# A change to a kernel

A Trainium2 kernel in Tile. Each change is traced through the code before it is run; then its result is given, and at the end why.

## The inputs

The reference program's inputs, by name, type and shape:

~~~text
x: float32 [64, 256, 256]
ctx_768: float32 [64, 77, 192]
L0_xattn_Wq: float32 [256, 512]
L0_xattn_Wk: float32 [192, 512]
L0_xattn_Wv: float32 [192, 512]
L0_xattn_Wo: float32 [512, 256]
L0_xattn_bo: float32 [256]
L0_ffn_sim_matrix: float32 [256, 16]
L0_ffn_gates: float32 [16]
L0_ffn_q_proj: float32 [16, 256, 64]
L0_ffn_k_proj: float32 [16, 256, 64]
L0_ffn_v_proj: float32 [16, 256, 64]
L0_ffn_o_proj: float32 [16, 64, 256]
~~~

## The kernel

This version passes the check below.

~~~python
from contextlib import ExitStack
import concourse.bass as bass
import concourse.tile as tile
from concourse import mybir
from concourse._compat import with_exitstack
from concourse.masks import make_identity
F32 = mybir.dt.float32
AF = mybir.ActivationFunctionType
ALU = mybir.AluOpType
AX = mybir.AxisListType
PSUM = bass.MemoryType.PSUM
P = 128
NB = 64
T = 256
NT = T // P
D = 256
NC = 77
DC = 192
CH = 96
H = 8
HP = H // 2
DH = 64
INNER = H * DH
E = 16
W3 = 3 * DH
GB = 4
SCALE = DH ** -0.5
EPS = 1e-5
TINY = 1e-12
MASKED = -1e30
PAD = -1e30
TAKEN = -2e30
@with_exitstack
def tile_xattn_ffn(
    ctx: ExitStack,
    tc: tile.TileContext,
    x: bass.AP,
    ctxT: bass.AP,
    wq: bass.AP,
    wk: bass.AP,
    wv: bass.AP,
    wo: bass.AP,
    bo: bass.AP,
    sim: bass.AP,
    gates: bass.AP,
    wqkv: bass.AP,
    wout: bass.AP,
    out: bass.AP,
):
    nc = tc.nc
    nb = x.shape[0]
    cpool = ctx.enter_context(tc.tile_pool(name="cpool", bufs=1))
    io = ctx.enter_context(tc.tile_pool(name="io", bufs=3))
    wk_p = ctx.enter_context(tc.tile_pool(name="wk", bufs=2))
    st_p = ctx.enter_context(tc.tile_pool(name="st", bufs=4))
    ps_p = ctx.enter_context(tc.tile_pool(name="ps", bufs=5, space=PSUM))
    pq_p = ctx.enter_context(tc.tile_pool(name="pq", bufs=3, space=PSUM))
    def bank(name):
        return ps_p.tile([P, 512], F32, tag="ps", name=name)
    xs = {}
    cts = {}
    def load_x(b):
        xs[b] = io.tile([P, NT, D], F32, tag="x", name=f"x_{b}", bufs=4)
        nc.sync.dma_start(xs[b], x[b].rearrange("(t p) d -> p t d", p=P))
    def load_ctx(g):
        n = min(GB, nb - g * GB) * NC
        cts[g] = io.tile([CH, 2, GB * NC], F32, tag="ct", name=f"ct_{g}", bufs=2)
        nc.sync.dma_start(
            cts[g][:, :, :n],
            ctxT[:, g * GB * NC : g * GB * NC + n].rearrange("(cc p) n -> p cc n", p=CH),
        )
    load_x(0)
    load_ctx(0)
    wk_sb = cpool.tile([CH, 2, INNER], F32, name="wk_sb")
    nc.sync.dma_start(wk_sb, wk.rearrange("(cc p) f -> p cc f", p=CH))
    wq_sb = cpool.tile([P, 2, INNER], F32, name="wq_sb")
    nc.sync.dma_start(wq_sb, wq.rearrange("(cc p) f -> p cc f", p=P))
    wv_sb = cpool.tile([CH, 2, INNER], F32, name="wv_sb")
    nc.sync.dma_start(wv_sb, wv.rearrange("(cc p) f -> p cc f", p=CH))
    bo_sb = cpool.tile([P, D], F32, name="bo_sb")
    nc.sync.dma_start(bo_sb, bo.rearrange("(o f) -> o f", o=1).broadcast_to([P, D]))
    gates_sb = cpool.tile([P, E], F32, name="gates_sb")
    nc.sync.dma_start(gates_sb, gates.rearrange("(o f) -> o f", o=1).broadcast_to([P, E]))
    sim_sb = cpool.tile([P, 2, E], F32, name="sim_sb")
    nc.sync.dma_start(sim_sb, sim.rearrange("(cc p) e -> p cc e", p=P))
    wo_sb = cpool.tile([P, HP, D], F32, name="wo_sb")
    nc.sync.dma_start(wo_sb, wo.rearrange("(j p) f -> p j f", p=P))
    wqkv_sb = cpool.tile([P, 2, E, W3], F32, name="wqkv_sb")
    nc.sync.dma_start(
        wqkv_sb.rearrange("p cc e d -> p cc (e d)"), wqkv.rearrange("(cc p) f -> p cc f", p=P)
    )
    wout_sb = cpool.tile([P, E // 2, D], F32, name="wout_sb")
    nc.sync.dma_start(wout_sb, wout.rearrange("(j p) f -> p j f", p=P))
    ident = cpool.tile([P, P], F32, name="ident")
    make_identity(nc, ident)
    mask = cpool.tile([P, 3, P], F32, name="mask")
    nc.gpsimd.memset(mask, 0.0)
    for blk in (0, 2):
        nc.gpsimd.affine_select(
            out=mask[:, blk, :],
            in_=mask[:, blk, :],
            compare_op=ALU.is_ge,
            fill=MASKED,
            base=0,
            pattern=[[-1, P]],
            channel_multiplier=1,
        )
    ones = cpool.tile([P, P], F32, name="ones")
    nc.gpsimd.memset(ones, 1.0)
    expo = cpool.tile([P, 2, NT], F32, name="expo")
    nc.gpsimd.memset(expo[:, 0, :], -0.5)
    nc.gpsimd.memset(expo[:, 1, :], 0.5)
    half = cpool.tile([P, E], F32, name="half")
    nc.gpsimd.memset(half, 0.5)
    lpad = []
    picks = []
    for k in range(2):
        lp = cpool.tile([P, NT, E + 8], F32, name=f"lpad_{k}")
        nc.gpsimd.memset(lp, PAD)
        lpad.append(lp)
        pk = cpool.tile([P, NT, 8], F32, name=f"picks_{k}")
        nc.gpsimd.memset(pk, PAD)
        picks.append(pk)
    sig = cpool.tile([P, E], F32, name="sig")
    nc.scalar.activation(sig, gates_sb, AF.Tanh, scale=0.5)
    nc.vector.tensor_scalar(sig, sig, 0.5, 0.5, op0=ALU.mult, op1=ALU.add)
    simn = cpool.tile([P, 2, E], F32, name="simn")
    def prepare_sim():
        sq = wk_p.tile([P, 2, E], F32, tag="simsq", name="simsq", bufs=1)
        nc.vector.tensor_tensor(sq, sim_sb, sim_sb, ALU.mult)
        ps = bank("ps_sim")
        for cc in range(2):
            nc.tensor.matmul(ps[:, :E], ones, sq[:, cc, :], start=cc == 0, stop=cc == 1)
        nrm = wk_p.tile([P, E], F32, tag="simn", name="simnrm", bufs=1)
        nc.vector.tensor_copy(nrm, ps[:, :E])
        root = wk_p.tile([P, E], F32, tag="simr", name="simroot", bufs=1)
        nc.gpsimd.tensor_tensor(root, nrm, half, ALU.pow)
        inv = wk_p.tile([P, E], F32, tag="simi", name="siminv", bufs=1)
        nc.vector.tensor_scalar(inv, root, TINY, None, op0=ALU.max)
        nc.vector.reciprocal(inv, inv)
        for cc in range(2):
            nc.vector.tensor_tensor(simn[:, cc, :], sim_sb[:, cc, :], inv, ALU.mult)
    def layernorm(src, tag, b, with_norm):
        stats = st_p.tile([P, NT, 6], F32, tag=f"bs{tag}", name=f"bs{tag}_{b}")
        mv = st_p.tile([P, NT, 2], F32, tag=f"mv{tag}", name=f"mv{tag}_{b}")
        for t in range(NT):
            nc.vector.bn_stats(stats[:, t, :], src[:, t, :])
            nc.vector.bn_aggr(mv[:, t, :], stats[:, t, :])
        base = st_p.tile([P, 2, NT], F32, tag=f"ba{tag}", name=f"ba{tag}_{b}")
        root = st_p.tile([P, 2, NT], F32, tag=f"ro{tag}", name=f"ro{tag}_{b}")
        k = 2 if with_norm else 1
        nc.vector.tensor_scalar(base[:, 0, :], mv[:, :, 1], EPS, None, op0=ALU.add)
        if with_norm:
            nc.vector.tensor_scalar(
                base[:, 1, :], mv[:, :, 1], float(D), 0.0, op0=ALU.mult, op1=ALU.max
            )
        nc.gpsimd.tensor_tensor(root[:, :k, :], base[:, :k, :], expo[:, :k, :], ALU.pow)
        y = wk_p.tile([P, NT, D], F32, tag=f"ln{tag}", name=f"ln{tag}_{b}")
        for t in range(NT):
            nc.vector.tensor_scalar(
                y[:, t, :],
                src[:, t, :],
                mv[:, t, 0:1],
                root[:, 0, t : t + 1],
                op0=ALU.subtract,
                op1=ALU.mult,
            )
        rn = None
        if with_norm:
            rn = st_p.tile([P, NT], F32, tag=f"rn{tag}", name=f"rn{tag}_{b}")
            nc.vector.tensor_tensor(rn, root[:, 0, :], root[:, 1, :], ALU.mult)
            nc.vector.tensor_scalar(rn, rn, TINY, None, op0=ALU.max)
            nc.vector.reciprocal(rn, rn)
        return y, rn
    def transposed(y, tag, b):
        ps = bank(f"pt{tag}_{b}")
        psv = ps.rearrange("p (c n) -> p c n", c=2)
        for c in range(2):
            for t in range(NT):
                nc.tensor.transpose(
                    psv[:, c, t * P : (t + 1) * P], y[:, t, c * P : (c + 1) * P], ident
                )
        yT = wk_p.tile([P, 2, T], F32, tag=f"T{tag}", name=f"T{tag}_{b}")
        nc.scalar.copy(yT.rearrange("p c n -> p (c n)"), ps)
        return yT
    kts = {}
    def project_k(g):
        n = min(GB, nb - g * GB) * NC
        kt = wk_p.tile([P, HP, GB * NC], F32, tag="kT", name=f"kT_{g}")
        for j in range(HP):
            ps = bank(f"pk_{g}_{j}")
            for cc in range(2):
                nc.tensor.matmul(
                    ps[:, :n],
                    wk_sb[:, cc, j * P : (j + 1) * P],
                    cts[g][:, cc, :n],
                    start=cc == 0,
                    stop=cc == 1,
                )
            nc.scalar.copy(kt[:, j, :n], ps[:, :n])
        kts[g] = kt
    x1s = {}
    def cross_attention(b):
        g, bl = divmod(b, GB)
        if bl == 0:
            project_k(g)
            yield
        if bl == 1 and (g + 1) * GB < nb:
            load_ctx(g + 1)
        if b + 2 < nb:
            load_x(b + 2)
        xt = xs.pop(b)
        kt, ct = kts[g], cts[g]
        y, _ = layernorm(xt, "a", b, False)
        xb = wk_p.tile([P, NT, D], F32, tag="xb", name=f"xb_{b}")
        for t in range(NT):
            nc.gpsimd.tensor_tensor(xb[:, t, :], xt[:, t, :], bo_sb, ALU.add)
        yT = transposed(y, "a", b)
        yield
        v = wk_p.tile([NC, INNER], F32, tag="v", name=f"v_{b}")
        ps = bank(f"pv_{b}")
        for cc in range(2):
            nc.tensor.matmul(
                ps[:NC, :],
                ct[:, cc, bl * NC : (bl + 1) * NC],
                wv_sb[:, cc, :],
                start=cc == 0,
                stop=cc == 1,
            )
        nc.scalar.copy(v, ps[:NC, :])
        yield
        qT = wk_p.tile([P, HP, T], F32, tag="qT", name=f"qT_{b}")
        for jj in range(2):
            ps = bank(f"pqT_{b}_{jj}")
            psv = ps.rearrange("p (j n) -> p j n", j=2)
            for j in range(2):
                h0 = (2 * jj + j) * P
                for cc in range(2):
                    nc.tensor.matmul(
                        psv[:, j, :],
                        wq_sb[:, cc, h0 : h0 + P],
                        yT[:, cc, :],
                        start=cc == 0,
                        stop=cc == 1,
                    )
            nc.scalar.copy(qT[:, 2 * jj : 2 * jj + 2, :].rearrange("p j n -> p (j n)"), ps)
            yield
        prT = wk_p.tile([NC, 2, HP, T], F32, tag="prT", name=f"prT_{b}")
        for t in range(NT):
            banks = [bank(f"psc_{b}_{t}_{r}") for r in range(2)]
            for j in range(HP):
                for r in range(2):
                    rows = slice(r * DH, (r + 1) * DH)
                    nc.tensor.matmul(
                        banks[r][:, j * NC : (j + 1) * NC],
                        qT[rows, j, t * P : (t + 1) * P],
                        kt[rows, j, bl * NC : (bl + 1) * NC],
                        start=True,
                        stop=True,
                    )
            mx = st_p.tile([P, 2, HP], F32, tag="mx", name=f"mx_{b}_{t}")
            pr = wk_p.tile([P, 2, HP, NC], F32, tag="pr", name=f"pr_{b}_{t}")
            for r in range(2):
                sc = banks[r][:, : HP * NC].rearrange("p (j n) -> p j n", j=HP)
                nc.vector.reduce_max(mx[:, r, :], sc, axis=AX.X)
                nc.vector.tensor_tensor(
                    pr[:, r, :, :],
                    sc,
                    mx[:, r, :].unsqueeze(2).broadcast_to([P, HP, NC]),
                    ALU.subtract,
                )
            prf = pr.rearrange("p r j n -> p (r j) n")
            nc.scalar.activation(prf, prf, AF.Exp, scale=SCALE)
            sm = st_p.tile([P, H], F32, tag="sm", name=f"sm_{b}_{t}")
            nc.vector.reduce_sum(sm, prf, axis=AX.X)
            nc.vector.reciprocal(sm, sm)
            nc.gpsimd.tensor_tensor(
                prf, prf, sm.unsqueeze(2).broadcast_to([P, H, NC]), ALU.mult
            )
            yield
            for r in range(2):
                ps = bank(f"ppT_{b}_{t}_{r}")
                for j in range(HP):
                    nc.tensor.transpose(ps[:NC, j * P : (j + 1) * P], pr[:, r, j, :], ident)
                nc.scalar.copy(
                    prT[:, r, :, t * P : (t + 1) * P],
                    ps[:NC, :].rearrange("p (j n) -> p j n", j=HP),
                )
            yield
        oT = wk_p.tile([P, HP, T], F32, tag="oT", name=f"oT_{b}")
        for jj in range(2):
            ps = bank(f"pav_{b}_{jj}")
            psv = ps.rearrange("p (j n) -> p j n", j=2)
            for j in range(2):
                for r in range(2):
                    h0 = (2 * (2 * jj + j) + r) * DH
                    nc.tensor.matmul(
                        psv[r * DH : (r + 1) * DH, j, :],
                        v[:, h0 : h0 + DH],
                        prT[:, r, 2 * jj + j, :],
                        start=True,
                        stop=True,
                    )
            nc.scalar.copy(oT[:, 2 * jj : 2 * jj + 2, :].rearrange("p j n -> p (j n)"), ps)
            yield
        ps = bank(f"pwo_{b}")
        psv = ps.rearrange("p (t n) -> p t n", t=NT)
        for t in range(NT):
            for j in range(HP):
                nc.tensor.matmul(
                    psv[:, t, :],
                    oT[:, j, t * P : (t + 1) * P],
                    wo_sb[:, j, :],
                    start=j == 0,
                    stop=j == HP - 1,
                )
        x1 = wk_p.tile([P, NT, D], F32, tag="x1", name=f"x1_{b}", bufs=3)
        nc.vector.tensor_tensor(x1, psv, xb, ALU.add)
        x1s[b] = x1
        yield
    def gating(b, hT, rn):
        lp, pk = lpad[b % 2], picks[b % 2]
        ps = bank(f"plg_{b}")
        psv = ps[:, : NT * E].rearrange("p (t e) -> p t e", t=NT)
        for t in range(NT):
            for cc in range(2):
                nc.tensor.matmul(
                    psv[:, t, :],
                    hT[:, cc, t * P : (t + 1) * P],
                    simn[:, cc, :],
                    start=cc == 0,
                    stop=cc == 1,
                )
        lg = lp[:, :, :E]
        top = st_p.tile([P, NT, 8], F32, tag="top", name=f"top_{b}")
        left = st_p.tile([P, NT, E + 8], F32, tag="left", name=f"left_{b}")
        for t in range(NT):
            nc.vector.scalar_tensor_tensor(
                lp[:, t, :E], psv[:, t, :], rn[:, t : t + 1], sig, op0=ALU.mult, op1=ALU.subtract
            )
            nc.vector.max(top[:, t, :], lp[:, t, :E])
        nc.vector.tensor_copy(pk[:, :, 0:2], top[:, :, 0:2])
        for t in range(NT):
            nc.vector.match_replace(left[:, t, :], pk[:, t, :], lp[:, t, :], TAKEN)
        idle = st_p.tile([P, NT, 1], F32, tag="idle", name=f"idle_{b}")
        nc.vector.tensor_scalar(idle, top[:, :, 0:1], 0.0, None, op0=ALU.is_le)
        gmax = st_p.tile([P, NT, 1], F32, tag="gmax", name=f"gmax_{b}")
        nc.vector.tensor_scalar(gmax, top[:, :, 0:1], 0.0, None, op0=ALU.max)
        full = [P, NT, E]
        msk = st_p.tile(full, F32, tag="msk", name=f"msk_{b}")
        nc.vector.scalar_tensor_tensor(
            msk, left[:, :, :E], 1.5 * PAD, idle.broadcast_to(full), op0=ALU.is_le, op1=ALU.mult
        )
        nc.vector.scalar_tensor_tensor(msk, lg, 0.0, msk, op0=ALU.is_gt, op1=ALU.add)
        rw = st_p.tile(full, F32, tag="rw", name=f"rw_{b}")
        nc.vector.scalar_tensor_tensor(
            rw, lg, 0.0, gmax.broadcast_to(full), op0=ALU.max, op1=ALU.subtract
        )
        nc.scalar.activation(rw, rw, AF.Exp)
        nc.vector.tensor_tensor(rw, rw, msk, ALU.mult)
        tot = st_p.tile([P, NT], F32, tag="tot", name=f"tot_{b}")
        nc.vector.reduce_sum(tot, rw, axis=AX.X)
        nc.vector.reciprocal(tot, tot)
        nc.vector.tensor_tensor(rw, rw, tot.unsqueeze(2).broadcast_to(full), ALU.mult)
        return rw
    def expert_attention(b):
        x1 = x1s.pop(b)
        h, rn = layernorm(x1, "f", b, True)
        hT = transposed(h, "f", b)
        rw = gating(b, hT, rn)
        yield
        acc = wk_p.tile([P, NT, W3], F32, tag="acc", name=f"acc_{b}")
        for t in range(NT):
            for g in range(E // 2):
                ps = pq_p.tile([P, 2, W3], F32, tag="pq", name=f"pq_{b}_{t}_{g}")
                for cc in range(2):
                    nc.tensor.matmul(
                        ps,
                        hT[:, cc, t * P : (t + 1) * P],
                        wqkv_sb[:, cc, 2 * g : 2 * g + 2, :],
                        start=cc == 0,
                        stop=cc == 1,
                    )
                for k in range(2):
                    e = 2 * g + k
                    if e == 0:
                        nc.vector.tensor_scalar(
                            acc[:, t, :], ps[:, k, :], rw[:, t, e : e + 1], None, op0=ALU.mult
                        )
                    else:
                        nc.vector.scalar_tensor_tensor(
                            acc[:, t, :],
                            ps[:, k, :],
                            rw[:, t, e : e + 1],
                            acc[:, t, :],
                            op0=ALU.mult,
                            op1=ALU.add,
                        )
                yield
        ps = bank(f"pqk_{b}")
        for t in range(NT):
            nc.tensor.transpose(ps[:, t * P : (t + 1) * P], acc[:, t, 0 : 2 * DH], ident)
        qT = wk_p.tile([DH, T], F32, tag="fqT", name=f"fqT_{b}")
        kT = wk_p.tile([DH, T], F32, tag="fkT", name=f"fkT_{b}")
        nc.scalar.copy(qT, ps[:DH, :T])
        nc.scalar.copy(kT, ps[DH:, :T])
        yield
        ps = bank(f"psf_{b}")
        nc.tensor.matmul(ps[:, :P], qT[:, :P], kT[:, :P], start=True, stop=True)
        nc.tensor.matmul(ps[:, P : 3 * P], qT[:, P:], kT, start=True, stop=True)
        pf = wk_p.tile([P, 3, P], F32, tag="pf", name=f"pf_{b}")
        nc.vector.tensor_tensor(
            pf, ps[:, : 3 * P].rearrange("p (k n) -> p k n", k=3), mask, ALU.add
        )
        mx = st_p.tile([P, NT], F32, tag="fmx", name=f"fmx_{b}")
        sm = st_p.tile([P, NT], F32, tag="fsm", name=f"fsm_{b}")
        blocks = (pf[:, 0, :], pf[:, 1:3, :].rearrange("p k n -> p (k n)"))
        for t in range(NT):
            nc.vector.reduce_max(mx[:, t : t + 1], blocks[t], axis=AX.X)
        nc.vector.tensor_scalar(mx, mx, -SCALE, None, op0=ALU.mult)
        for t in range(NT):
            nc.scalar.activation(
                blocks[t],
                blocks[t],
                AF.Exp,
                bias=mx[:, t : t + 1],
                scale=SCALE,
                accum_out=sm[:, t : t + 1],
            )
        nc.vector.reciprocal(sm, sm)
        rwn = st_p.tile([P, NT, E], F32, tag="rwn", name=f"rwn_{b}")
        nc.vector.tensor_tensor(
            rwn, rw, sm.unsqueeze(2).broadcast_to([P, NT, E]), ALU.mult
        )
        yield
        ps = bank(f"pfT_{b}")
        for k in range(3):
            nc.tensor.transpose(ps[:, k * P : (k + 1) * P], pf[:, k, :], ident)
        pfT = wk_p.tile([P, 3, P], F32, tag="pfT", name=f"pfT_{b}")
        nc.scalar.copy(pfT.rearrange("p k n -> p (k n)"), ps[:, : 3 * P])
        yield
        ps = bank(f"pfa_{b}")
        nc.tensor.matmul(ps[:, :DH], pfT[:, 0, :], acc[:, 0, 2 * DH :], start=True, stop=True)
        nc.tensor.matmul(
            ps[:, DH : 2 * DH], pfT[:, 1, :], acc[:, 0, 2 * DH :], start=True, stop=False
        )
        nc.tensor.matmul(
            ps[:, DH : 2 * DH], pfT[:, 2, :], acc[:, 1, 2 * DH :], start=False, stop=True
        )
        at = wk_p.tile([P, NT, DH], F32, tag="at", name=f"at_{b}")
        nc.vector.tensor_copy(at.rearrange("p t d -> p (t d)"), ps[:, : NT * DH])
        mixed = wk_p.tile([P, NT, E, DH], F32, tag="mixed", name=f"mixed_{b}")
        for t in range(NT):
            nc.gpsimd.tensor_tensor(
                mixed[:, t, :, :],
                at[:, t : t + 1, :].broadcast_to([P, E, DH]),
                rwn[:, t, :].unsqueeze(2).broadcast_to([P, E, DH]),
                ALU.mult,
            )
        yield
        mixT = wk_p.tile([P, NT, E // 2, P], F32, tag="mixT", name=f"mixT_{b}")
        for t in range(NT):
            for jj in range(2):
                ps = bank(f"pmT_{b}_{t}_{jj}")
                for j in range(4):
                    e = 2 * (4 * jj + j)
                    nc.tensor.transpose(
                        ps[:, j * P : (j + 1) * P],
                        mixed[:, t, e : e + 2, :].rearrange("p e d -> p (e d)"),
                        ident,
                    )
                nc.scalar.copy(
                    mixT[:, t, 4 * jj : 4 * jj + 4, :].rearrange("p j n -> p (j n)"), ps
                )
                yield
        ps = bank(f"po_{b}")
        psv = ps.rearrange("p (t n) -> p t n", t=NT)
        for t in range(NT):
            for j in range(E // 2):
                nc.tensor.matmul(
                    psv[:, t, :],
                    mixT[:, t, j, :],
                    wout_sb[:, j, :],
                    start=j == 0,
                    stop=j == E // 2 - 1,
                )
        res = io.tile([P, NT, D], F32, tag="res", name=f"res_{b}")
        nc.vector.tensor_tensor(res, psv, x1, ALU.add)
        nc.sync.dma_start(out[b].rearrange("(t p) d -> p t d", p=P), res)
        yield
    if nb > 1:
        load_x(1)
    for b in range(nb + 1):
        a = cross_attention(b) if b < nb else iter(())
        f = expert_attention(b - 1) if b > 0 else iter(())
        more = True
        while more:
            more = False
            for gen, steps in ((f, 2), (a, 1)):
                for _ in range(steps):
                    if next(gen, a) is None:
                        more = True
        if b == 0:
            prepare_sim()
def kernel(**inputs):
    import numpy as np
    import concourse.bacc as bacc
    from concourse.bass_utils import run_bass_kernel_spmd
    a = {k: np.asarray(v) for k, v in inputs.items()}
    qkv = np.concatenate(
        [a["L0_ffn_q_proj"], a["L0_ffn_k_proj"], a["L0_ffn_v_proj"]], axis=2
    )
    arrays = {
        "x": a["x"],
        "ctxT": a["ctx_768"].reshape(-1, DC).T,
        "wq": a["L0_xattn_Wq"],
        "wk": a["L0_xattn_Wk"],
        "wv": a["L0_xattn_Wv"],
        "wo": a["L0_xattn_Wo"],
        "bo": a["L0_xattn_bo"],
        "sim": a["L0_ffn_sim_matrix"],
        "gates": a["L0_ffn_gates"],
        "wqkv": qkv.transpose(1, 0, 2).reshape(D, E * W3),
        "wout": a["L0_ffn_o_proj"].reshape(E * DH, D),
    }
    arrays = {k: np.ascontiguousarray(v) for k, v in arrays.items()}
    nc = bacc.Bacc("TRN2", target_bir_lowering=False, num_devices=1)
    args = [
        nc.dram_tensor(k, v.shape, mybir.dt.from_np(v.dtype), kind="ExternalInput").ap()
        for k, v in arrays.items()
    ]
    shape = a["x"].shape
    args.append(nc.dram_tensor("out", shape, F32, kind="ExternalOutput").ap())
    with tile.TileContext(nc) as tc:
        tile_xattn_ffn(tc, *args)
    r = run_bass_kernel_spmd(nc, [arrays], core_ids=[0])
    return r.results[0]["out"]
~~~

## The check

Each version is built for the chip and then run in the instruction-level simulator with its race detector on. The run must end, and the outputs must be finite and agree with the reference within bounds. A version can fail by a data race, a semaphore race, a deadlock, NaN or inf, wrong values, a read of memory that it has not written, or a refusal by the build. The simulator fills memory that was never written with NaN and refuses most reads of bytes that still belong to an earlier tile. Tile gives a tile its slot at its first write; tiles of one tag take their slots in the order in which the code first writes them, while other ready work may be reordered; a deadlock over slots is found when the kernel is built.

## Change 1, to the kernel above

~~~diff
--- before.py
+++ after.py
@@ -71,6 +71,10 @@
         )
     load_x(0)
     load_ctx(0)
+    gates_sb = cpool.tile([P, E], F32, name="gates_sb")
+    nc.sync.dma_start(gates_sb, gates.rearrange("(o f) -> o f", o=1).broadcast_to([P, E]))
+    sim_sb = cpool.tile([P, 2, E], F32, name="sim_sb")
+    nc.sync.dma_start(sim_sb, sim.rearrange("(cc p) e -> p cc e", p=P))
     wk_sb = cpool.tile([CH, 2, INNER], F32, name="wk_sb")
     nc.sync.dma_start(wk_sb, wk.rearrange("(cc p) f -> p cc f", p=CH))
     wq_sb = cpool.tile([P, 2, INNER], F32, name="wq_sb")
@@ -79,10 +83,6 @@
     nc.sync.dma_start(wv_sb, wv.rearrange("(cc p) f -> p cc f", p=CH))
     bo_sb = cpool.tile([P, D], F32, name="bo_sb")
     nc.sync.dma_start(bo_sb, bo.rearrange("(o f) -> o f", o=1).broadcast_to([P, D]))
-    gates_sb = cpool.tile([P, E], F32, name="gates_sb")
-    nc.sync.dma_start(gates_sb, gates.rearrange("(o f) -> o f", o=1).broadcast_to([P, E]))
-    sim_sb = cpool.tile([P, 2, E], F32, name="sim_sb")
-    nc.sync.dma_start(sim_sb, sim.rearrange("(cc p) e -> p cc e", p=P))
     wo_sb = cpool.tile([P, HP, D], F32, name="wo_sb")
     nc.sync.dma_start(wo_sb, wo.rearrange("(j p) f -> p j f", p=P))
     wqkv_sb = cpool.tile([P, 2, E, W3], F32, name="wqkv_sb")
@@ -199,7 +199,8 @@
                 )
             nc.scalar.copy(kt[:, j, :n], ps[:, :n])
         kts[g] = kt
-    x1s = {}
+    routed = {}
+    combined = {}
     def cross_attention(b):
         g, bl = divmod(b, GB)
         if bl == 0:
@@ -245,7 +246,7 @@
                     )
             nc.scalar.copy(qT[:, 2 * jj : 2 * jj + 2, :].rearrange("p j n -> p (j n)"), ps)
             yield
-        prT = wk_p.tile([NC, 2, HP, T], F32, tag="prT", name=f"prT_{b}")
+        prs = []
         for t in range(NT):
             banks = [bank(f"psc_{b}_{t}_{r}") for r in range(2)]
             for j in range(HP):
@@ -277,11 +278,14 @@
             nc.gpsimd.tensor_tensor(
                 prf, prf, sm.unsqueeze(2).broadcast_to([P, H, NC]), ALU.mult
             )
+            prs.append(pr)
             yield
+        prT = wk_p.tile([NC, 2, HP, T], F32, tag="prT", name=f"prT_{b}")
+        for t in range(NT):
             for r in range(2):
                 ps = bank(f"ppT_{b}_{t}_{r}")
                 for j in range(HP):
-                    nc.tensor.transpose(ps[:NC, j * P : (j + 1) * P], pr[:, r, j, :], ident)
+                    nc.tensor.transpose(ps[:NC, j * P : (j + 1) * P], prs[t][:, r, j, :], ident)
                 nc.scalar.copy(
                     prT[:, r, :, t * P : (t + 1) * P],
                     ps[:NC, :].rearrange("p (j n) -> p j n", j=HP),
@@ -314,9 +318,14 @@
                     start=j == 0,
                     stop=j == HP - 1,
                 )
-        x1 = wk_p.tile([P, NT, D], F32, tag="x1", name=f"x1_{b}", bufs=3)
+        x1 = wk_p.tile([P, NT, D], F32, tag="x1", name=f"x1_{b}", bufs=4)
         nc.vector.tensor_tensor(x1, psv, xb, ALU.add)
-        x1s[b] = x1
+        yield
+        h, rn = layernorm(x1, "f", b, True)
+        yield
+        hT = transposed(h, "f", b)
+        yield
+        routed[b] = (x1, hT, gating(b, hT, rn))
         yield
     def gating(b, hT, rn):
         lp, pk = lpad[b % 2], picks[b % 2]
@@ -363,13 +372,9 @@
         nc.vector.reciprocal(tot, tot)
         nc.vector.tensor_tensor(rw, rw, tot.unsqueeze(2).broadcast_to(full), ALU.mult)
         return rw
-    def expert_attention(b):
-        x1 = x1s.pop(b)
-        h, rn = layernorm(x1, "f", b, True)
-        hT = transposed(h, "f", b)
-        rw = gating(b, hT, rn)
-        yield
-        acc = wk_p.tile([P, NT, W3], F32, tag="acc", name=f"acc_{b}")
+    def expert_projections(b):
+        x1, hT, rw = routed.pop(b)
+        acc = wk_p.tile([P, NT, W3], F32, tag="acc", name=f"acc_{b}", bufs=3)
         for t in range(NT):
             for g in range(E // 2):
                 ps = pq_p.tile([P, 2, W3], F32, tag="pq", name=f"pq_{b}_{t}_{g}")
@@ -397,6 +402,9 @@
                             op1=ALU.add,
                         )
                 yield
+        combined[b] = (x1, rw, acc)
+    def expert_attention(b):
+        x1, rw, acc = combined.pop(b)
         ps = bank(f"pqk_{b}")
         for t in range(NT):
             nc.tensor.transpose(ps[:, t * P : (t + 1) * P], acc[:, t, 0 : 2 * DH], ident)
@@ -488,20 +496,22 @@
         nc.vector.tensor_tensor(res, psv, x1, ALU.add)
         nc.sync.dma_start(out[b].rearrange("(t p) d -> p t d", p=P), res)
         yield
+    prepare_sim()
     if nb > 1:
         load_x(1)
-    for b in range(nb + 1):
-        a = cross_attention(b) if b < nb else iter(())
-        f = expert_attention(b - 1) if b > 0 else iter(())
-        more = True
-        while more:
-            more = False
-            for gen, steps in ((f, 2), (a, 1)):
-                for _ in range(steps):
-                    if next(gen, a) is None:
-                        more = True
-        if b == 0:
-            prepare_sim()
+    stages = ((cross_attention, 18), (expert_projections, 16), (expert_attention, 10))
+    for i in range(nb + len(stages) - 1):
+        order = []
+        running = []
+        for n, (stage, steps) in enumerate(stages):
+            if 0 <= i - n < nb:
+                running.append(stage(i - n))
+                order += [((k + 0.5) / steps, running[-1]) for k in range(steps)]
+        for _, run in sorted(order, key=lambda o: o[0]):
+            next(run, None)
+        for run in running:
+            for _ in run:
+                pass
 def kernel(**inputs):
     import numpy as np
     import concourse.bacc as bacc
~~~

### Trace

1. The diff in order.
   - The `gates_sb` and `sim_sb` loads move ahead of the weight loads.
   - `x1s` becomes `routed` and `combined`.
   - `prT` is now named after both score passes, and `prs` keeps two tiles of tag `pr`.
   - `x1` goes from 3 to 4 bufs.
   - The layernorm, transpose and gating of the expert half move into `cross_attention` (tags `lnf`, `Tf`, `rw`, and `lpad`/`picks` by b % 2).
   - `expert_projections` is split off, with `acc` at 3 bufs and `pq` banks.
   - `expert_attention` starts from `combined`.
   - `prepare_sim()` moves to the front, and the driver becomes a three-stage merge.

2. Does any moved read come before its bytes? `sig` reads `gates_sb`, whose DMA is still written earlier. `prepare_sim()` reads `sim_sb`, `ones` and `half`, all written before the call. `gating(0)` now runs in trip i = 0 and reads `simn`. The old call, after trip 0, would have been too late, but the new one precedes the driver. `gating` is defined below `cross_attention` but is called only once the generators run. Closed.

3. Do the dictionary handoffs hold?
   - `cross_attention(b)` yields 1 (only when bl == 0) + 1 + 1 + 2 + 2 + 2 + 2 + 1 + 1 + 1 + 1 = 15 times at most, and 18 calls are ordered. `next(run, None)` tolerates the surplus. `routed[b]` is set before its last yield.
   - `expert_projections` yields 2 * 8 = 16 times, and its 16 calls stop at the sixteenth yield, before `combined[b] = (x1, rw, acc)`. Is that assignment lost? The loop `for _ in run: pass` resumes it, so it is set in trip b + 1.
   - `expert_attention` yields 9 times against 10 calls.
   - Trip 0 runs cross(0) alone. Trip 1 runs cross(1) and projections(0), where `routed[0]` exists. Trip 2 adds attention(0), where `combined[0]` exists.
   - The last trip, i = nb + 1, runs attention(nb - 1) only. Every pop meets its key, and every block gets its output DMA.

4. Can longer lifetimes form a slot cycle? A slot is taken at first write, so it is enough that in code order the tile n places back has had its last read.
   - `x1` is written late in trip b and last read in trip b + 2 by `tensor_tensor(res, psv, x1, ALU.add)`. In trip 2, x1_2 is written while x1_0 and x1_1 live: 3 of 4 slots. x1_4 needs x1_0's slot, free after trip 2.
   - `rw` is written in trip b and read in b + 1 (`rw[:, t, e : e + 1]`) and in b + 2 (`rwn`). Again at most 3 live, and `st_p` has 4.
   - `hT` has 2 slots. hT_1 is written in trip 1 while projections(0) may still read hT_0. hT_2 comes in trip 2, after the drain of projections(0). Closed.
   - `acc` is filled in trip b + 1 and last read in b + 2 by the `pfa` matmuls. acc_1 is written beside acc_0, and acc_3 reuses acc_0's slot in trip 4.

5. `pr` has exactly 2 bufs, and both tiles now live at once. pr_0_0 and pr_0_1 fill slots 0 and 1 and are read by the transposes on `prs[t]`. Does a third `pr` come before those? The next one is pr_1_0 in cross(1), which starts after cross(0) is drained. Within a block no third exists. `prs.append(pr)` comes after the GpSimd multiply, so each transpose reads normalised probabilities. With t = 0 and t = 1 the column slices of `prT` are 0:128 and 128:256, so all 256 are written before the `oT` matmuls. `prT` has 2 slots and is only first written later than before.

6. Other tags that move: `lnf`, the `f` statistics and `rn` are written and consumed inside cross(b), so successive blocks do not overlap in code order. `top`, `left`, `idle`, `gmax`, `msk` and `tot` live within one `gating` call. `lpad[b % 2]` is rewritten by block b + 2, whose write follows all reads of `lg` in block b, and `rw` is a separate tile, so later stages never read `lpad`. The 8 pad columns are not touched: writes go to `lp[:, t, :E]`. `picks` is rewritten only in columns 0:2, leaving PAD in the other six.

7. PSUM: 5 + 3 = 8 banks. Does any bank stay held across a yield, so that three generators together exhaust five? Each `bank(...)` has its copy or vector read before the next yield. The scores hold two banks in one step and release both there. The gating bank is read by `scalar_tensor_tensor` inside `gating`. A `pq` tile is read twice before its yield. So the code order itself is a schedule in which every bank frees before it is needed again, and no cycle appears.

8. Accumulation bits: could interleaving put another stage's `start` inside an open group? Groups sit in separately named banks and no generator yields inside one. The plg groups run t = 0 cc 0, 1 and then t = 1, so the second clear comes after the first group is complete. The Trainium skill's PSUM page says such a clear touches bits, not data. The two row tiles of the scores keep separate `banks[r]`, as that page's row-tile collision requires.

9. Space, since `x1` grows 2048 B and `acc` 1536 B per partition.
   - cpool 53712.
   - io 8192 + 4928 + 6144 = 19264.
   - wk: sim tiles 320, ln 8192, T 8192, kT 9856, xb 4096, v 4096, qT 8192, prT 16384, pr 4928, oT 8192, x1 8192, acc 4608, fqT/fkT 4096, pf 3072, pfT 3072, at 1024, mixed 16384, mixT 16384, which is 129280.
   - st: 944 * 4 = 3776.
   - The sum is 206032 B. Rounding small tiles to 32 B adds roughly 1.1 KB, giving near 207200. The skill's SBUF page leaves about 208 KiB, 212992 B. It fits by more than 5 KiB.

10. Inputs: `load_x(b + 2)` still runs in cross(b), so at most three x tiles live in four slots. `load_ctx(g + 1)` at bl == 1 takes the slot of g - 1, whose last reader `pv` ran in the previous group; `ct` is read by no later stage. Same for `kT`. New driver work adds no engine operand: GpSimd still touches SBUF only, and every PSUM read is ScalarE or VectorE.

11. Weighing: no handoff, slot count or bank fails. The riskiest new access is the pair of live `pr` tiles in two slots, closed because both are read by `prs[t]` transposes before the next block's first `pr` write. Next is `combined[b]` after the last yield, closed by the draining loop. The forecast is that the version passes.

Verdict before the run: it passes the check (chance of passing: 93 in 100).

### Result

The version passed the check.

## Why change 1 passed

A near version read memory that it had not written, or went out of bounds:

~~~text
RuntimeError: Attempt to read data for sbuf tensor simn_126 (id: 27) accessed memory that's uninitialized
~~~

From that version to this one:

~~~diff
--- before.py
+++ after.py
@@ -72,4 +72,8 @@
     load_x(0)
     load_ctx(0)
+    gates_sb = cpool.tile([P, E], F32, name="gates_sb")
+    nc.sync.dma_start(gates_sb, gates.rearrange("(o f) -> o f", o=1).broadcast_to([P, E]))
+    sim_sb = cpool.tile([P, 2, E], F32, name="sim_sb")
+    nc.sync.dma_start(sim_sb, sim.rearrange("(cc p) e -> p cc e", p=P))
     wk_sb = cpool.tile([CH, 2, INNER], F32, name="wk_sb")
     nc.sync.dma_start(wk_sb, wk.rearrange("(cc p) f -> p cc f", p=CH))
@@ -80,8 +84,4 @@
     bo_sb = cpool.tile([P, D], F32, name="bo_sb")
     nc.sync.dma_start(bo_sb, bo.rearrange("(o f) -> o f", o=1).broadcast_to([P, D]))
-    gates_sb = cpool.tile([P, E], F32, name="gates_sb")
-    nc.sync.dma_start(gates_sb, gates.rearrange("(o f) -> o f", o=1).broadcast_to([P, E]))
-    sim_sb = cpool.tile([P, 2, E], F32, name="sim_sb")
-    nc.sync.dma_start(sim_sb, sim.rearrange("(cc p) e -> p cc e", p=P))
     wo_sb = cpool.tile([P, HP, D], F32, name="wo_sb")
     nc.sync.dma_start(wo_sb, wo.rearrange("(j p) f -> p j f", p=P))
@@ -497,4 +497,5 @@
         nc.sync.dma_start(out[b].rearrange("(t p) d -> p t d", p=P), res)
         yield
+    prepare_sim()
     if nb > 1:
         load_x(1)
@@ -512,6 +513,4 @@
             for _ in run:
                 pass
-        if i == 0:
-            prepare_sim()
 def kernel(**inputs):
     import numpy as np
~~~

The riskiest spot is `simn`. In the kernel before the change, `gating(0)` ran inside `expert_attention(0)`, in trip 1, so `prepare_sim()` at the end of trip 0 wrote `simn` first. The change moves gating into `cross_attention`, so `gating(0)` reads `simn[:, cc, :]` in trip 0. The line that keeps this right is `prepare_sim()` ahead of the driver loop.

The near version kept `if i == 0:` with `prepare_sim()` after the trip. Its matmul for `plg_0` was then written before any write of `simn`, and the simulator stopped with "sbuf tensor simn_126 (id: 27) accessed memory that's uninitialized". The deciding rule comes from the code and the language's dependency tracking: a read is ordered behind writes already recorded, so a write issued later in the code cannot feed it. The message confirms the tensor; the reading instruction is likely the gating matmul, which it does not name.

The moved loads of `gates_sb` and `sim_sb` do not decide this. Both orders put them before `prepare_sim()`. What the near version's read would do on a chip was not run.

The other longer lifetimes also fit: `x1` has at most 3 live in 4 slots, `acc` has 3 slots, and the two `pr` tiles are read before the next block writes that tag.

The trace in hindsight. The forecast was right. Step 2 decided it: it placed `gating(0)` in trip 0, said the old call "would have been too late", and found the new one ahead of the driver, which is exactly what separates the near version. The recount agrees: 15, 16 and 9 yields, 206032 B before rounding, and 8 PSUM banks. Step 11 ranked the `pr` pair as the riskiest access and left out `simn`, although step 2 had closed it. The result settles the doubts over slot cycles, space and the handoff through `combined` for the build, since `combined.pop(b)` is Python that runs while the kernel is traced. No step rested on left-out lines; only the rounding in step 9 was estimated.

To carry over. When a consumer moves to an earlier pipeline stage, find the first trip in which it now runs and check that every one-time setup it reads, here `prepare_sim()` for `simn`, is called before that trip in code order.
